# A change to a kernel

A Trainium2 kernel in raw Bass. Each change is traced through the code before it is run; then its result is given, and at the end why.

## The reference

~~~python
import numpy as np
import jax
import jax.numpy as jnp
def _softmax(x, axis=-1):
    return jax.nn.softmax(x, axis=axis)
def _gelu(x):
    return jax.nn.gelu(x, approximate=True)
def _silu(x):
    return jax.nn.silu(x)
def _sigmoid(x):
    return jax.nn.sigmoid(x)
def _layernorm(x, axis=-1, eps=1e-05):
    m = jnp.mean(x, axis=axis, keepdims=True)
    v = jnp.var(x, axis=axis, keepdims=True)
    return (x - m) / jnp.sqrt(v + eps)
def _scatter_add(tgt, idx, src, axis=0):
    return tgt.at[idx].add(src)
def _segment_sum(src, seg, n):
    return jax.ops.segment_sum(src, seg, n)
kernel_name = 'mk_adj_preln_d1_adj_r2_eeea70'
def setup_inputs(seed: int=0):
    np.random.seed(seed)
    _w = jnp.asarray
    def _rec_inputs():
        import jax
        import jax.numpy as jnp
        _gk = jax.random.key(seed)
        x = -0.0005207 + 1.001 * jax.random.normal(jax.random.fold_in(_gk, 1), (4096, 128), jnp.float32)
        _a = jax.random.bernoulli(jax.random.fold_in(_gk, 2), 0.00195312, (4096, 4096))
        adj = _a.astype(jnp.int32)
        return (x, adj)
    x, adj = _rec_inputs()
    def _L0_gnn_setup():
        import jax, jax.numpy as jnp
        import numpy as np
        ALPHA = 0.2
        MASK_VAL = -9000000000000000.0
        key = jax.random.key(seed)
        k1, k2, k3, k4 = jax.random.split(key, 4)
        N, Fin, Fout = (4096, 128, 128)
        h = jax.random.normal(k1, (N, Fin), dtype=jnp.float32)
        adj = jax.random.randint(k2, (N, N), 0, 2, dtype=jnp.int32)
        W = jax.random.normal(k3, (Fin, Fout), dtype=jnp.float32) * 0.06
        a = jax.random.normal(k4, (2 * Fout, 1), dtype=jnp.float32) * 0.06
        return {'h': h, 'adj': adj, 'W': W, 'a': a}
    _L0_gnn_all = _L0_gnn_setup()
    _L0_gnn_in = {k: v for k, v in _L0_gnn_all.items() if k in ('W', 'a')}
    del _L0_gnn_all
    return {'x': x, 'adj': adj, 'L0_gnn_W': _L0_gnn_in['W'], 'L0_gnn_a': _L0_gnn_in['a']}
def reference(x, adj, L0_gnn_W, L0_gnn_a):
    import jax
    import jax.numpy as jnp
    def _L0_gnn_ref(h, adj, W, a):
        import jax, jax.numpy as jnp
        import numpy as np
        ALPHA = 0.2
        MASK_VAL = -9000000000000000.0
        Fout = W.shape[1]
        Wh = h @ W
        a1, a2 = (a[:Fout, 0], a[Fout:, 0])
        e = (Wh @ a1)[:, None] + (Wh @ a2)[None, :]
        e = jnp.where(e > 0, e, ALPHA * e)
        e = jnp.where(adj > 0, e, MASK_VAL)
        attention = jax.nn.softmax(e, axis=1)
        h_prime = attention @ Wh
        return jax.nn.elu(h_prime)
    h = jnp.maximum(_layernorm(x, axis=-1), 0.0)
    x = x + _L0_gnn_ref(h, adj, L0_gnn_W, L0_gnn_a)
    return x
_drawn_inputs = setup_inputs
def setup_inputs(seed=0):
    import zlib
    import numpy as np
    out = dict(_drawn_inputs(seed))
    spreads = {}
    factors = {}
    for name, (base, spread) in spreads.items():
        noise = np.random.default_rng([zlib.crc32(name.encode()), seed]).standard_normal(out[name].shape)
        drawn = base * np.exp(spread * noise) if base else spread * noise
        out[name] = jnp.asarray(drawn.astype(out[name].dtype))
    for name, factor in factors.items():
        out[name] = (out[name] * factor).astype(out[name].dtype)
    return out
~~~

## The kernel

This version passes the check below.

~~~python
from contextlib import ExitStack
import math
import concourse.bass as bass
from concourse import mybir
ALU = mybir.AluOpType
ACT = mybir.ActivationFunctionType
AX = mybir.AxisListType
F32 = mybir.dt.float32
F16 = mybir.dt.float16
BF16 = mybir.dt.bfloat16
I32 = mybir.dt.int32
U32 = mybir.dt.uint32
U8 = mybir.dt.uint8
P = 128
Q4 = 4
GROUP = Q4 * P
EPS = 1e-5
ALPHA = 0.2
B = 1.0 - ALPHA
LOG_WEIGHT = 7.5 * math.log(2.0)
LOG_VALUE = 10.0 * math.log(2.0)
SEED = 2.0 ** -60
RING = 4
POOL_TILES = 2
def bass_graph_attention(nc: bass.Bass, x: bass.AP, adj: bass.AP, w: bass.AP, a: bass.AP, out: bass.AP):
    N, F = x.shape
    T = N // P
    G = N // GROUP
    CT = 8
    CHUNK = CT * P
    C = N // CHUNK
    H = G // RING
    STEPS = T // CT
    V = F + 1
    VP = V + 3
    LO, HI = 0, 1
    assert F == P and w.shape == (F, F) and T % CT == 0 and G % RING == 0 and STEPS >= 2
    x_v = x.rearrange("(g p q) f -> p g q f", p=P, q=Q4)
    out_v = out.rearrange("(g p q) f -> g p q f", p=P, q=Q4)
    adj_v = adj.rearrange("(r p q) (g j) -> g r p q j", p=P, q=Q4, j=GROUP)
    with ExitStack() as ctx:
        def sb(name, shape, dt):
            return ctx.enter_context(nc.sbuf_tensor(name, shape, dt))
        def ps(name, shape, dt):
            return ctx.enter_context(nc.psum_tensor(name, shape, dt))
        def sem(name):
            return ctx.enter_context(nc.semaphore(name))
        x_sb = sb("x_sb", [P, T, F], F32)
        raw = sb("raw", [P, RING, CT, GROUP], I32)
        mask = sb("mask", [P, RING, CT, GROUP], U8)
        words = sb("words", [P, RING, CHUNK], F32)
        g_row = sb("g_row", [P, N], F32)
        val = sb("val", [P, T, 2, VP], F16)
        h_t = sb("h_t", [P, N], F32)
        hn = sb("hn", [P, 2, CT, F], F32)
        v32 = sb("v32", [P, 2, CT, F], F32)
        w_sb = sb("w_sb", [P, F], F32)
        a_row = sb("a_row", [P, 2, F], F32)
        wa_prod = sb("wa_prod", [P, 2, F], F32)
        wa = sb("wa", [P, 2], F32)
        ident = sb("ident", [P, P], F32)
        ident_b = sb("ident_b", [P, P], BF16)
        seed_w = sb("seed_w", [P, P], BF16)
        log_weight = sb("log_weight", [P, 1], F32)
        log_value = sb("log_value", [P, 1], F32)
        step_bias = sb("step_bias", [P, 1], F32)
        minus_half = sb("minus_half", [P, CT], F32)
        stats = sb("stats", [P, T, 6], F32)
        mv = sb("mv", [P, T, 2], F32)
        var_eps = sb("var_eps", [P, T], F32)
        rstd = sb("rstd", [P, T], F32)
        nmr = sb("nmr", [P, T], F32)
        gq = sb("gq", [P, 2, T], F32)
        gq_hi = sb("gq_hi", [P, 2, T], F32)
        gq_word = sb("gq_word", [P, 2, T], F32)
        dv = sb("dv", [P, T], F32)
        h_sums = sb("h_sums", [P, 2 * STEPS], F32)
        h_sum = sb("h_sum", [P, 1], F32)
        mean32 = sb("mean32", [P, 3, V], F32)
        mean_hl = sb("mean_hl", [P, 2, 3, V], F16)
        acc_sb = sb("acc_sb", [P, 3, 3, V], F32)
        rz = sb("rz", [P, 3, 3], F32)
        hp = sb("hp", [P, CT, F], F32)
        neg = sb("neg", [P, CT, F], F32)
        pos = sb("pos", [P, CT, F], F32)
        res = sb("res", [P, CT, F], F32)
        acc = ps("acc", [P, 3, 512], F32)
        mask_t = ps("mask_t", [P, 2, 2, 512], F32)
        f_ps = ps("f_ps", [P, 512], F32)
        words_h = words[:].bitcast(F16).rearrange("p s (i e) -> p s i e", e=2)
        gq_word_h = gq_word[:].bitcast(F16).rearrange("p u (t e) -> p u t e", e=2)
        mask_pairs = mask[:].bitcast(BF16).rearrange("p s t (j h) -> p s t j h", h=2)
        maskt_pairs = mask_t[:].bitcast(BF16)
        maskt_bytes = mask_t[:].bitcast(U8).rearrange("p s h (i e) -> p s h i e", e=2)
        def acc_of(t):
            return acc[:, t // 3, (t % 3) * V:(t % 3 + 1) * V]
        x_in = [sem(f"x_in{k}") for k in range(STEPS)]
        w_in = sem("w_in")
        raw_in = [sem(f"raw_in{s}") for s in range(RING)]
        pool_bytes = sem("pool_bytes")
        act_bytes = sem("act_bytes")
        turned = sem("turned")
        words_ready = sem("words_ready")
        words_free = sem("words_free")
        acc_free = sem("acc_free")
        ident_ready = sem("ident_ready")
        consts = sem("consts")
        dve_chain = sem("dve_chain")
        var_ready = sem("var_ready")
        rstd_ready = sem("rstd_ready")
        hn_ready = sem("hn_ready")
        wa_ready = sem("wa_ready")
        ht_ps = sem("ht_ps")
        ht_ready = sem("ht_ready")
        f_ready = sem("f_ready")
        wh_ps = sem("wh_ps")
        exps_ready = sem("exps_ready")
        word_ready = sem("word_ready")
        v32_ready = sem("v32_ready")
        vh_ready = sem("vh_ready")
        vl_ready = sem("vl_ready")
        z_ready = sem("z_ready")
        grow_ps = sem("grow_ps")
        grow_ready = sem("grow_ready")
        hsum_ready = sem("hsum_ready")
        mean_ps = sem("mean_ps")
        mean_ready = sem("mean_ready")
        rz_ready = sem("rz_ready")
        hp_ready = sem("hp_ready")
        neg_ready = sem("neg_ready")
        pos_ready = sem("pos_ready")
        ex_ready = sem("ex_ready")
        sum_ready = sem("sum_ready")
        res_ready = sem("res_ready")
        out_done = sem("out_done")
        block = ctx.enter_context(nc.Block())
        @block.sync
        def _(sp):
            for k in range(STEPS):
                sp.dma_start(x_sb[:, k * CT:(k + 1) * CT, :].rearrange("p (g q) f -> p g q f", q=Q4),
                             x_v[:, 2 * k:2 * k + 2]).then_inc(x_in[k], 16)
                if k == 0:
                    sp.dma_start(w_sb[:], w).then_inc(w_in, 16)
                    sp.dma_start(a_row[:], a.rearrange("(k f) o -> o k f", k=2).broadcast_to([P, 2, F])).then_inc(w_in, 16)
            def load(c, g, s):
                for r in range(2):
                    sp.dma_start(raw[:, s, r * Q4:(r + 1) * Q4],
                                 adj_v[bass.ds(g, 1), bass.ds(c * 2 + r, 1)].rearrange("o r p q j -> (o r p) q j")
                                 ).then_inc(raw_in[s], 16)
            with sp.Fori(0, C) as c:
                with sp.Fori(0, H) as h:
                    for s in range(RING):
                        sp.wait_ge(pool_bytes, (c * H + h) * RING + s + 1)
                        sp.wait_ge(act_bytes, (c * H + h) * RING + s + 1)
                        load(c, h * RING + s, s)
            sp.wait_ge(out_done, 16 * 2 * C)
        @block.gpsimd
        def _(pool):
            nc.gpsimd.memset(ident[:], 0.0).then_inc(ident_ready, 1)
            pool.wait_ge(ident_ready, 1)
            nc.gpsimd.affine_select(out=ident[:], in_=ident[:], compare_op=ALU.not_equal, fill=1.0, base=0,
                                    pattern=[[-1, P]], channel_multiplier=1).then_inc(ident_ready, 1)
            pool.wait_ge(ident_ready, 2)
            nc.gpsimd.tensor_copy(ident_b[:], ident[:]).then_inc(ident_ready, 1)
            nc.gpsimd.memset(seed_w[:], SEED / P).then_inc(consts, 1)
            pool.sem_inc(pool_bytes, RING)
            pool.sem_inc(act_bytes, RING)
            pool.sem_inc(hp_ready, 1)
            for k in range(STEPS):
                t0 = k * CT
                pool.wait_ge(var_ready, k + 1)
                nc.gpsimd.tensor_tensor(rstd[:, t0:t0 + CT], var_eps[:, t0:t0 + CT], minus_half[:], ALU.pow).then_inc(rstd_ready, 1)
            for k in range(STEPS):
                t0 = k * CT
                pool.wait_ge(vh_ready, k + 1)
                nc.gpsimd.tensor_tensor(val[:, t0:t0 + CT, 0 + 1, 0:F], v32[:, k % 2], val[:, t0:t0 + CT, 0, 0:F],
                                        ALU.subtract).then_inc(vl_ready, 1)
            def to_bytes(c, h):
                for s in range(RING):
                    pool.wait_ge(raw_in[s], (c * H + h + 1) * 32)
                    pool.wait_ge(turned, (c * H + h) * RING + s + 1)
                    pool.nop(nofuse=True)
                    nc.gpsimd.tensor_scalar(mask[:, s, 0:POOL_TILES], raw[:, s, 0:POOL_TILES], 0, None,
                                            ALU.is_gt).then_inc(pool_bytes, 1)
            def tail(c):
                pool.wait_ge(rz_ready, c + 1)
                for b in range(3):
                    n = min(3, CT - 3 * b)
                    last = nc.gpsimd.tensor_tensor(hp[:, 3 * b:3 * b + n], acc_sb[:, b, 0:n, 0:F],
                                                   rz[:, b, 0:n].unsqueeze(2).broadcast_to([P, n, F]), ALU.mult)
                last.then_inc(hp_ready, 1)
                pool.wait_ge(hp_ready, c + 2)
                pool.nop(nofuse=True)
                nc.gpsimd.tensor_scalar(neg[:], hp[:], 0.0, None, ALU.min).then_inc(neg_ready, 1)
                pool.wait_ge(pos_ready, c + 1)
                nc.gpsimd.tensor_tensor(pos[:], pos[:], x_sb[:, bass.ds(c * CT, CT)], ALU.add).then_inc(sum_ready, 1)
            with pool.Fori(0, H) as h:
                to_bytes(0, h)
            with pool.Fori(1, C) as c:
                to_bytes(c, 0)
                tail(c - 1)
                for h in range(1, H):
                    to_bytes(c, h)
            pool.drain().then_inc(pool_bytes, 1)
            tail(C - 1)
        @block.scalar
        def _(act):
            act.sem_inc(acc_free, 3)
            act.wait_ge(consts, 4)
            for k in range(STEPS):
                t0 = k * CT
                for b in range(2):
                    act.wait_ge(ht_ps, 2 * k + b + 1)
                    nc.scalar.activation(h_t[:, t0 * P + b * 512:t0 * P + (b + 1) * 512], mask_t[:, k % 2, b, :], ACT.Relu,
                                         accum_out=h_sums[:, 2 * k + b:2 * k + b + 1]).then_inc(ht_ready, 1)
                act.wait_ge(f_ready, k + 1)
                f1, f2 = (f_ps[:, 0:2 * CT].rearrange("p (t u) -> p t u", u=2)[:, :, u] for u in range(2))
                nc.scalar.activation(gq[:, 0, t0:t0 + CT], f1, ACT.Exp, scale=-B, bias=log_weight[:, 0:1]).then_inc(exps_ready, 1)
                nc.scalar.activation(gq[:, 1, t0:t0 + CT], f2, ACT.Exp, scale=B, bias=log_weight[:, 0:1]).then_inc(exps_ready, 1)
                nc.scalar.activation(dv[:, t0:t0 + CT], f2, ACT.Exp, scale=ALPHA, bias=log_value[:, 0:1]).then_inc(exps_ready, 1)
                for b in range(2):
                    act.wait_ge(grow_ps, 2 * k + b + 1)
                    nc.scalar.copy(g_row[:, t0 * P + b * 512:t0 * P + (b + 1) * 512], mask_t[:, k % 2, b, :]).then_inc(grow_ready, 1)
                act.wait_ge(v32_ready, 2 * k + 2)
                nc.scalar.copy(val[:, t0:t0 + CT, 0, 0:F], v32[:, k % 2]).then_inc(vh_ready, 1)
            def to_bytes(c, h):
                for s in range(RING):
                    act.wait_ge(raw_in[s], (c * H + h + 1) * 32)
                    act.wait_ge(turned, (c * H + h) * RING + s + 1)
                    nc.scalar.activation(mask[:, s, POOL_TILES:CT], raw[:, s, POOL_TILES:CT], ACT.Sigmoid, scale=64.0,
                                         bias=step_bias[:, 0:1]).then_inc(act_bytes, 1)
            def tail(c):
                act.wait_ge(words_free, RING + (c + 1) * G * Q4)
                act.wait_ge(hp_ready, c + 1)
                for b in range(3):
                    nc.scalar.copy(acc_sb[:, b], acc[:, b, 0:3 * V].rearrange("p (t v) -> p t v", v=V)).then_inc(acc_free, 1)
                act.wait_ge(hp_ready, c + 2)
                nc.scalar.activation(pos[:], hp[:], ACT.Relu).then_inc(pos_ready, 1)
                act.wait_ge(neg_ready, c + 1)
                nc.scalar.activation(neg[:], neg[:], ACT.Exp).then_inc(ex_ready, 1)
            def store(c):
                act.wait_ge(res_ready, c + 1)
                for r in range(2):
                    act.dma_start(out_v[bass.ds(2 * c + r, 1)].rearrange("o p q f -> (o p) q f"),
                                  res[:, r * Q4:(r + 1) * Q4]).then_inc(out_done, 16)
            with act.Fori(0, H) as h:
                to_bytes(0, h)
            with act.Fori(1, C) as c:
                to_bytes(c, 0)
                tail(c - 1)
                store(c - 1)
                for h in range(1, H):
                    to_bytes(c, h)
                act.wait_ge(out_done, 32 * c)
            act.drain().then_inc(act_bytes, 1)
            tail(C - 1)
            store(C - 1)
        @block.vector
        def _(dve):
            links = [0]
            def link(ins):
                links[0] += 1
                ins.then_inc(dve_chain, 1)
                dve.wait_ge(dve_chain, links[0])
            dve.sem_inc(words_ready, Q4)
            nc.vector.memset(log_weight[:], LOG_WEIGHT).then_inc(consts, 1)
            nc.vector.memset(log_value[:], LOG_VALUE).then_inc(consts, 1)
            nc.vector.memset(step_bias[:], -32.0).then_inc(consts, 1)
            link(nc.vector.memset(minus_half[:], -0.5))
            def moments(k):
                dve.wait_ge(x_in[k], 16)
                for t in range(k * CT, (k + 1) * CT):
                    last = nc.vector.bn_stats(stats[:, t, :], x_sb[:, t, :])
                link(last)
                for t in range(k * CT, (k + 1) * CT):
                    last = nc.vector.bn_aggr(mv[:, t, :], stats[:, t, :])
                link(last)
                nc.vector.tensor_scalar(var_eps[:, k * CT:(k + 1) * CT], mv[:, k * CT:(k + 1) * CT, 1], EPS, None,
                                        ALU.add).then_inc(var_ready, 1)
            def normalise(k):
                dve.wait_ge(rstd_ready, k + 1)
                tt = slice(k * CT, (k + 1) * CT)
                link(nc.vector.scalar_tensor_tensor(nmr[:, tt], mv[:, tt, 0], -1.0, rstd[:, tt], ALU.mult, ALU.mult))
                if k >= 2:
                    dve.wait_ge(ht_ps, 2 * k - 2)
                for i in range(CT):
                    t = k * CT + i
                    last = nc.vector.tensor_scalar(hn[:, k % 2, i], x_sb[:, t], rstd[:, t:t + 1], nmr[:, t:t + 1],
                                                   ALU.mult, ALU.add)
                last.then_inc(hn_ready, 1)
            def make_words(k):
                tt = slice(k * CT, (k + 1) * CT)
                dve.wait_ge(exps_ready, 3 * k + 3)
                link(nc.vector.tensor_scalar(gq_hi[:, :, tt].bitcast(U32), gq[:, :, tt].bitcast(U32), 0xFFFFE000, None,
                                             ALU.bitwise_and))
                nc.vector.tensor_copy(gq_word_h[:, :, tt, HI], gq_hi[:, :, tt]).then_inc(word_ready, 1)
                nc.vector.tensor_tensor(gq_word_h[:, :, tt, LO], gq[:, :, tt], gq_hi[:, :, tt], ALU.subtract).then_inc(word_ready, 1)
                link(nc.vector.tensor_copy(val[:, tt, 0, F], dv[:, tt]))
                nc.vector.tensor_tensor(val[:, tt, 1, F], dv[:, tt], val[:, tt, 0, F], ALU.subtract).then_inc(z_ready, 1)
            def weigh(k):
                if k >= 2:
                    dve.wait_ge(vl_ready, k - 1)
                for b in range(2):
                    dve.wait_ge(wh_ps, 2 * k + b + 1)
                    t0 = k * CT + b * Q4
                    nc.vector.tensor_tensor(v32[:, k % 2, b * Q4:(b + 1) * Q4], acc[:, b, :].rearrange("p (t f) -> p t f", f=F),
                                            dv[:, t0:t0 + Q4].unsqueeze(2).broadcast_to([P, Q4, F]), ALU.mult
                                            ).then_inc(v32_ready, 1)
            moments(0)
            dve.wait_ge(w_in, 32)
            link(nc.vector.tensor_tensor(wa_prod[:], a_row[:], w_sb[:].unsqueeze(1).broadcast_to([P, 2, F]), ALU.mult))
            nc.vector.tensor_reduce(wa[:], wa_prod[:], AX.X, ALU.add).then_inc(wa_ready, 1)
            normalise(0)
            for k in range(STEPS):
                if k + 1 < STEPS:
                    moments(k + 1)
                    normalise(k + 1)
                make_words(k)
                weigh(k)
            dve.wait_ge(ht_ready, 2 * STEPS)
            nc.vector.tensor_reduce(h_sum[:], h_sums[:], AX.X, ALU.add).then_inc(hsum_ready, 1)
            dve.wait_ge(mean_ps, 1)
            link(nc.vector.memset(mean32[:], 2.0 ** 10))
            for b in range(3):
                last = nc.vector.tensor_scalar(mean32[:, b, 0:F], f_ps[:, 128:128 + F], 2.0 ** 10 / N, None, ALU.mult)
            link(last)
            link(nc.vector.tensor_copy(mean_hl[:, 0], mean32[:]))
            nc.vector.tensor_tensor(mean_hl[:, 1], mean32[:], mean_hl[:, 0], ALU.subtract).then_inc(mean_ready, 1)
            dve.wait_ge(grow_ready, 2 * STEPS)
            def weights(c, h, s):
                for q in range(Q4):
                    u = (c * H + h) * RING + s
                    if q == 0:
                        dve.wait_ge(turned, RING + u + 1)
                    dve.wait_ge(words_free, u * Q4 + q + 1)
                    nc.vector.scalar_tensor_tensor(words[:, q, :], g_row[:, bass.ds(c * CHUNK, CHUNK)],
                                                   gq_word[:, 1, bass.ds((h * RING + s) * Q4 + q, 1)],
                                                   maskt_bytes[:, s % 2, q // 2, :, q % 2], ALU.max, ALU.mult).then_inc(words_ready, 1)
            def reciprocals(c):
                dve.wait_ge(acc_free, 3 * (c + 2))
                nc.vector.reciprocal(rz[:], acc_sb[:, :, :, F]).then_inc(rz_ready, 1)
            def result(c):
                dve.wait_ge(ex_ready, c + 1)
                dve.wait_ge(sum_ready, c + 1)
                nc.vector.scalar_tensor_tensor(res[:], neg[:], -1.0, pos[:], ALU.add, ALU.add).then_inc(res_ready, 1)
            with dve.Fori(0, H) as h:
                for s in range(RING):
                    weights(0, h, s)
            with dve.Fori(1, C) as c:
                weights(c, 0, 0)
                reciprocals(c - 1)
                for s in range(1, RING):
                    weights(c, 0, s)
                result(c - 1)
                for h in range(1, H):
                    for s in range(RING):
                        weights(c, h, s)
            reciprocals(C - 1)
            result(C - 1)
        @block.tensor
        def _(pe):
            pe.sem_inc(turned, RING)
            pe.sem_inc(words_free, RING)
            pe.wait_ge(ident_ready, 3)
            def turn_x(k):
                pe.wait_ge(hn_ready, k + 1)
                if k >= 2:
                    pe.wait_ge(grow_ready, 2 * k - 2)
                for i in range(CT):
                    ins = nc.tensor.transpose(mask_t[:, k % 2, i // Q4, (i % Q4) * P:(i % Q4 + 1) * P], hn[:, k % 2, i], ident[:])
                    if i % Q4 == Q4 - 1:
                        ins.then_inc(ht_ps, 1)
            turn_x(0)
            for k in range(STEPS):
                if k + 1 < STEPS:
                    turn_x(k + 1)
                pe.wait_ge(wa_ready, 1)
                pe.wait_ge(ht_ready, 2 * k + 2)
                if k >= 1:
                    pe.wait_ge(exps_ready, 3 * k)
                for i in range(CT):
                    t = k * CT + i
                    last = nc.tensor.matmul(f_ps[:, 2 * i:2 * i + 2], h_t[:, t * P:(t + 1) * P], wa[:], start=True, stop=True)
                last.then_inc(f_ready, 1)
                for i in range(CT):
                    t = k * CT + i
                    if i % Q4 == 0 and k >= 1:
                        pe.wait_ge(v32_ready, 2 * k - 1 + i // Q4)
                    ins = nc.tensor.matmul(acc[:, i // Q4, (i % Q4) * P:(i % Q4 + 1) * P], h_t[:, t * P:(t + 1) * P], w_sb[:],
                                           start=True, stop=True)
                    if i % Q4 == Q4 - 1:
                        ins.then_inc(wh_ps, 1)
                pe.wait_ge(word_ready, 2 * k + 2)
                for i in range(CT):
                    t = k * CT + i
                    ins = nc.tensor.transpose(mask_t[:, k % 2, i // Q4, (i % Q4) * P:(i % Q4 + 1) * P],
                                              gq_word[:, 0, t:t + 1].broadcast_to([P, P]), ident[:])
                    if i % Q4 == Q4 - 1:
                        ins.then_inc(grow_ps, 1)
            pe.wait_ge(hsum_ready, 1)
            nc.tensor.matmul(f_ps[:, 128:128 + F], h_sum[:, 0:1].broadcast_to([P, P]), w_sb[:], start=True, stop=True).then_inc(mean_ps, 1)
            def turn(u, s):
                pe.wait_ge(pool_bytes, RING + u + 1)
                pe.wait_ge(act_bytes, RING + u + 1)
                for half in range(2):
                    for i in range(CT):
                        last = nc.tensor.transpose(maskt_pairs[:, s % 2, half, i * P:(i + 1) * P], mask_pairs[:, s, i, :, half],
                                                   ident_b[:])
                last.then_inc(turned, 1)
            pe.wait_ge(grow_ready, 2 * STEPS)
            turn(0, 0)
            pe.wait_ge(mean_ready, 1)
            pe.wait_ge(v32_ready, 2 * STEPS)
            pe.wait_ge(vl_ready, STEPS)
            pe.wait_ge(z_ready, STEPS)
            with pe.Fori(0, C) as c:
                for b in range(3):
                    pe.wait_ge(acc_free, 3 * c + b + 1)
                    for e in range(2):
                        nc.tensor.matmul(acc[:, b, 0:3 * V], seed_w[:], mean_hl[:, e].rearrange("p t v -> p (t v)"),
                                         start=(e == 0), stop=False, skip_group_check=True)
                with pe.Fori(0, H) as h:
                    for s in range(RING):
                        u = (c * H + h) * RING + s
                        pe.wait_ge(words_ready, (u + 1) * Q4)
                        turn(u + 1, (s + 1) % RING)
                        for q in range(Q4):
                            pe.wait_ge(words_ready, (u + 1) * Q4 + q + 1)
                            tile = (h * RING + s) * Q4 + q
                            for t in range(CT):
                                for part, e in ((HI, 0), (HI, 1), (LO, 0)):
                                    last = nc.tensor.matmul(acc_of(t), words_h[:, q, t * P:(t + 1) * P, part],
                                                            val[:, bass.ds(tile, 1), e, 0:V].rearrange("p o v -> p (o v)"),
                                                            start=False, stop=False, skip_group_check=True)
                            last.then_inc(words_free, 1)
_INS = ['x', 'adj', 'L0_gnn_W', 'L0_gnn_a']
_OUTS = [((4096, 128), 'float32')]
def kernel(**inputs):
    import numpy as _np
    import concourse.bacc as _bacc
    from concourse import mybir as _mybir
    from concourse.bass_utils import run_bass_kernel_spmd as _run
    nc = _bacc.Bacc("TRN2", target_bir_lowering=False, num_devices=1)
    arrays, args = {}, []
    for name in _INS:
        a = _np.ascontiguousarray(inputs[name])
        arrays[f"in_{name}_dram"] = a
        args.append(nc.dram_tensor(f"in_{name}_dram", a.shape, _mybir.dt.from_np(a.dtype), kind="ExternalInput").ap())
    for i, (shape, dtype) in enumerate(_OUTS):
        dt = _mybir.dt.from_np(_np.dtype(dtype))
        args.append(nc.dram_tensor(f"out_{i}_dram", shape, dt, kind="ExternalOutput").ap())
    bass_graph_attention(nc, *args)
    r = _run(nc, [arrays], core_ids=[0])
    got = tuple(r.results[0][f"out_{i}_dram"] for i in range(len(_OUTS)))
    return got[0]
~~~

## The check

Each version is built for the chip and then run in the instruction-level simulator with its race detector on. The run must end, and the outputs must be finite and agree with the reference within bounds. A version can fail by a data race, a semaphore race, a deadlock, NaN or inf, wrong values, a read of memory that it has not written, or a refusal by the build. The simulator fills memory that was never written with NaN and refuses most reads of bytes that still belong to an earlier tile.

## Change 1, to the kernel above

~~~diff
--- before.py
+++ after.py
@@ -21,6 +21,7 @@
 LOG_VALUE = 10.0 * math.log(2.0)
 SEED = 2.0 ** -60
 RING = 4
+DVE_HN, ACT_HN, POOL_HN = range(0, 4), range(4, 6), range(6, 8)
 POOL_TILES = 2
 def bass_graph_attention(nc: bass.Bass, x: bass.AP, adj: bass.AP, w: bass.AP, a: bass.AP, out: bass.AP):
     N, F = x.shape
@@ -33,6 +34,9 @@
     STEPS = T // CT
     V = F + 1
     VP = V + 3
+    BT = 3
+    SLOTS = 3 * BT
+    W2 = F + 2
     LO, HI = 0, 1
     assert F == P and w.shape == (F, F) and T % CT == 0 and G % RING == 0 and STEPS >= 2
     x_v = x.rearrange("(g p q) f -> p g q f", p=P, q=Q4)
@@ -54,10 +58,9 @@
         h_t = sb("h_t", [P, N], F32)
         hn = sb("hn", [P, 2, CT, F], F32)
         v32 = sb("v32", [P, 2, CT, F], F32)
-        w_sb = sb("w_sb", [P, F], F32)
+        w_sb = sb("w_sb", [P, W2], F32)
         a_row = sb("a_row", [P, 2, F], F32)
         wa_prod = sb("wa_prod", [P, 2, F], F32)
-        wa = sb("wa", [P, 2], F32)
         ident = sb("ident", [P, P], F32)
         ident_b = sb("ident_b", [P, P], BF16)
         seed_w = sb("seed_w", [P, P], BF16)
@@ -70,10 +73,10 @@
         var_eps = sb("var_eps", [P, T], F32)
         rstd = sb("rstd", [P, T], F32)
         nmr = sb("nmr", [P, T], F32)
-        gq = sb("gq", [P, 2, T], F32)
-        gq_hi = sb("gq_hi", [P, 2, T], F32)
-        gq_word = sb("gq_word", [P, 2, T], F32)
-        dv = sb("dv", [P, T], F32)
+        gq = sb("gq", [P, 2, STEPS * SLOTS], F32)
+        gq_hi = sb("gq_hi", [P, 2, STEPS * SLOTS], F32)
+        gq_word = sb("gq_word", [P, 2, STEPS * SLOTS], F32)
+        dv = sb("dv", [P, STEPS * SLOTS], F32)
         h_sums = sb("h_sums", [P, 2 * STEPS], F32)
         h_sum = sb("h_sum", [P, 1], F32)
         mean32 = sb("mean32", [P, 3, V], F32)
@@ -83,17 +86,20 @@
         hp = sb("hp", [P, CT, F], F32)
         neg = sb("neg", [P, CT, F], F32)
         pos = sb("pos", [P, CT, F], F32)
-        res = sb("res", [P, CT, F], F32)
         acc = ps("acc", [P, 3, 512], F32)
         mask_t = ps("mask_t", [P, 2, 2, 512], F32)
-        f_ps = ps("f_ps", [P, 512], F32)
+        spread = ps("spread", [P, 512], F32)
         words_h = words[:].bitcast(F16).rearrange("p s (i e) -> p s i e", e=2)
         gq_word_h = gq_word[:].bitcast(F16).rearrange("p u (t e) -> p u t e", e=2)
         mask_pairs = mask[:].bitcast(BF16).rearrange("p s t (j h) -> p s t j h", h=2)
         maskt_pairs = mask_t[:].bitcast(BF16)
         maskt_bytes = mask_t[:].bitcast(U8).rearrange("p s h (i e) -> p s h i e", e=2)
         def acc_of(t):
-            return acc[:, t // 3, (t % 3) * V:(t % 3 + 1) * V]
+            return acc[:, t // BT, (t % BT) * V:(t % BT + 1) * V]
+        def projected(b, n):
+            return acc[:, b, 0:n * W2].rearrange("p (t f) -> p t f", f=W2)
+        def of_step(k, n=CT):
+            return slice(k * SLOTS, k * SLOTS + n)
         x_in = [sem(f"x_in{k}") for k in range(STEPS)]
         w_in = sem("w_in")
         raw_in = [sem(f"raw_in{s}") for s in range(RING)]
@@ -108,11 +114,14 @@
         dve_chain = sem("dve_chain")
         var_ready = sem("var_ready")
         rstd_ready = sem("rstd_ready")
-        hn_ready = sem("hn_ready")
+        nmr_ready = sem("nmr_ready")
+        hn_dve = sem("hn_dve")
+        hn_act = sem("hn_act")
+        hn_pool = sem("hn_pool")
         wa_ready = sem("wa_ready")
         ht_ps = sem("ht_ps")
         ht_ready = sem("ht_ready")
-        f_ready = sem("f_ready")
+        pad_ready = sem("pad_ready")
         wh_ps = sem("wh_ps")
         exps_ready = sem("exps_ready")
         word_ready = sem("word_ready")
@@ -120,7 +129,7 @@
         vh_ready = sem("vh_ready")
         vl_ready = sem("vl_ready")
         z_ready = sem("z_ready")
-        grow_ps = sem("grow_ps")
+        spread_ps = sem("spread_ps")
         grow_ready = sem("grow_ready")
         hsum_ready = sem("hsum_ready")
         mean_ps = sem("mean_ps")
@@ -140,7 +149,7 @@
                 sp.dma_start(x_sb[:, k * CT:(k + 1) * CT, :].rearrange("p (g q) f -> p g q f", q=Q4),
                              x_v[:, 2 * k:2 * k + 2]).then_inc(x_in[k], 16)
                 if k == 0:
-                    sp.dma_start(w_sb[:], w).then_inc(w_in, 16)
+                    sp.dma_start(w_sb[:, 0:F], w).then_inc(w_in, 16)
                     sp.dma_start(a_row[:], a.rearrange("(k f) o -> o k f", k=2).broadcast_to([P, 2, F])).then_inc(w_in, 16)
             def load(c, g, s):
                 for r in range(2):
@@ -166,15 +175,25 @@
             pool.sem_inc(pool_bytes, RING)
             pool.sem_inc(act_bytes, RING)
             pool.sem_inc(hp_ready, 1)
+            def inverse_deviation(k):
+                tt = slice(k * CT, (k + 1) * CT)
+                pool.wait_ge(var_ready, k + 1)
+                nc.gpsimd.tensor_tensor(rstd[:, tt], var_eps[:, tt], minus_half[:], ALU.pow).then_inc(rstd_ready, 1)
+                pool.wait_ge(nmr_ready, k + 1)
+                if k >= 2:
+                    pool.wait_ge(ht_ps, 2 * k - 2)
+                for i in POOL_HN:
+                    t = k * CT + i
+                    last = nc.gpsimd.tensor_scalar(hn[:, k % 2, i], x_sb[:, t], rstd[:, t:t + 1], nmr[:, t:t + 1], ALU.mult, ALU.add)
+                last.then_inc(hn_pool, 1)
+            inverse_deviation(0)
+            inverse_deviation(1)
             for k in range(STEPS):
-                t0 = k * CT
-                pool.wait_ge(var_ready, k + 1)
-                nc.gpsimd.tensor_tensor(rstd[:, t0:t0 + CT], var_eps[:, t0:t0 + CT], minus_half[:], ALU.pow).then_inc(rstd_ready, 1)
-            for k in range(STEPS):
-                t0 = k * CT
+                tt = slice(k * CT, (k + 1) * CT)
                 pool.wait_ge(vh_ready, k + 1)
-                nc.gpsimd.tensor_tensor(val[:, t0:t0 + CT, 0 + 1, 0:F], v32[:, k % 2], val[:, t0:t0 + CT, 0, 0:F],
-                                        ALU.subtract).then_inc(vl_ready, 1)
+                nc.gpsimd.tensor_tensor(val[:, tt, 1, 0:F], v32[:, k % 2], val[:, tt, 0, 0:F], ALU.subtract).then_inc(vl_ready, 1)
+                if k + 2 < STEPS:
+                    inverse_deviation(k + 2)
             def to_bytes(c, h):
                 for s in range(RING):
                     pool.wait_ge(raw_in[s], (c * H + h + 1) * 32)
@@ -207,22 +226,48 @@
         def _(act):
             act.sem_inc(acc_free, 3)
             act.wait_ge(consts, 4)
+            def normalise(k):
+                act.wait_ge(nmr_ready, k + 1)
+                if k >= 2:
+                    act.wait_ge(ht_ps, 2 * k - 2)
+                for i in ACT_HN:
+                    t = k * CT + i
+                    last = nc.scalar.activation(hn[:, k % 2, i], x_sb[:, t], ACT.Identity, scale=rstd[:, t:t + 1], bias=nmr[:, t:t + 1])
+                last.then_inc(hn_act, 1)
+            def activations(k):
+                for b in range(2):
+                    c0 = k * CHUNK + b * GROUP
+                    act.wait_ge(ht_ps, 2 * k + b + 1)
+                    nc.scalar.activation(h_t[:, c0:c0 + GROUP], mask_t[:, k % 2, b, :], ACT.Relu,
+                                         accum_out=h_sums[:, 2 * k + b:2 * k + b + 1]).then_inc(ht_ready, 1)
+            def exponentials(k):
+                act.wait_ge(wh_ps, 3 * k + 3)
+                f1, f2 = (acc[:, :, 0:BT * W2].rearrange("p b (t f) -> p b t f", f=W2)[:, :, :, F + u] for u in range(2))
+                ss = of_step(k, SLOTS)
+                for row, f, scale, bias in ((dv[:, ss], f2, ALPHA, log_value), (gq[:, 0, ss], f1, -B, log_weight),
+                                            (gq[:, 1, ss], f2, B, log_weight)):
+                    nc.scalar.activation(row.rearrange("p (b t) -> p b t", t=BT), f, ACT.Exp, scale=scale,
+                                         bias=bias[:, 0:1]).then_inc(exps_ready, 1)
+            def spread_out(k, b):
+                c0 = k * CHUNK + b * GROUP
+                act.wait_ge(spread_ps, 2 * k + b + 1)
+                nc.scalar.copy(g_row[:, c0:c0 + GROUP], spread[:]).then_inc(grow_ready, 1)
+            act.wait_ge(pad_ready, 1)
+            normalise(0)
+            normalise(1)
+            activations(0)
             for k in range(STEPS):
-                t0 = k * CT
-                for b in range(2):
-                    act.wait_ge(ht_ps, 2 * k + b + 1)
-                    nc.scalar.activation(h_t[:, t0 * P + b * 512:t0 * P + (b + 1) * 512], mask_t[:, k % 2, b, :], ACT.Relu,
-                                         accum_out=h_sums[:, 2 * k + b:2 * k + b + 1]).then_inc(ht_ready, 1)
-                act.wait_ge(f_ready, k + 1)
-                f1, f2 = (f_ps[:, 0:2 * CT].rearrange("p (t u) -> p t u", u=2)[:, :, u] for u in range(2))
-                nc.scalar.activation(gq[:, 0, t0:t0 + CT], f1, ACT.Exp, scale=-B, bias=log_weight[:, 0:1]).then_inc(exps_ready, 1)
-                nc.scalar.activation(gq[:, 1, t0:t0 + CT], f2, ACT.Exp, scale=B, bias=log_weight[:, 0:1]).then_inc(exps_ready, 1)
-                nc.scalar.activation(dv[:, t0:t0 + CT], f2, ACT.Exp, scale=ALPHA, bias=log_value[:, 0:1]).then_inc(exps_ready, 1)
-                for b in range(2):
-                    act.wait_ge(grow_ps, 2 * k + b + 1)
-                    nc.scalar.copy(g_row[:, t0 * P + b * 512:t0 * P + (b + 1) * 512], mask_t[:, k % 2, b, :]).then_inc(grow_ready, 1)
-                act.wait_ge(v32_ready, 2 * k + 2)
-                nc.scalar.copy(val[:, t0:t0 + CT, 0, 0:F], v32[:, k % 2]).then_inc(vh_ready, 1)
+                exponentials(k)
+                if k >= 1:
+                    spread_out(k - 1, 1)
+                if k + 1 < STEPS:
+                    activations(k + 1)
+                spread_out(k, 0)
+                act.wait_ge(v32_ready, 3 * k + 3)
+                nc.scalar.copy(val[:, k * CT:(k + 1) * CT, 0, 0:F], v32[:, k % 2]).then_inc(vh_ready, 1)
+                if k + 2 < STEPS:
+                    normalise(k + 2)
+            spread_out(STEPS - 1, 1)
             def to_bytes(c, h):
                 for s in range(RING):
                     act.wait_ge(raw_in[s], (c * H + h + 1) * 32)
@@ -235,23 +280,23 @@
                 for b in range(3):
                     nc.scalar.copy(acc_sb[:, b], acc[:, b, 0:3 * V].rearrange("p (t v) -> p t v", v=V)).then_inc(acc_free, 1)
                 act.wait_ge(hp_ready, c + 2)
+                act.wait_ge(res_ready, c + 1)
                 nc.scalar.activation(pos[:], hp[:], ACT.Relu).then_inc(pos_ready, 1)
                 act.wait_ge(neg_ready, c + 1)
                 nc.scalar.activation(neg[:], neg[:], ACT.Exp).then_inc(ex_ready, 1)
             def store(c):
-                act.wait_ge(res_ready, c + 1)
+                act.wait_ge(res_ready, c + 2)
                 for r in range(2):
                     act.dma_start(out_v[bass.ds(2 * c + r, 1)].rearrange("o p q f -> (o p) q f"),
-                                  res[:, r * Q4:(r + 1) * Q4]).then_inc(out_done, 16)
+                                  x_sb[:, bass.ds(c * CT + r * Q4, Q4)]).then_inc(out_done, 16)
             with act.Fori(0, H) as h:
                 to_bytes(0, h)
             with act.Fori(1, C) as c:
                 to_bytes(c, 0)
                 tail(c - 1)
-                store(c - 1)
                 for h in range(1, H):
                     to_bytes(c, h)
-                act.wait_ge(out_done, 32 * c)
+                store(c - 1)
             act.drain().then_inc(act_bytes, 1)
             tail(C - 1)
             store(C - 1)
@@ -266,7 +311,9 @@
             nc.vector.memset(log_weight[:], LOG_WEIGHT).then_inc(consts, 1)
             nc.vector.memset(log_value[:], LOG_VALUE).then_inc(consts, 1)
             nc.vector.memset(step_bias[:], -32.0).then_inc(consts, 1)
+            nc.vector.memset(acc[:, :, (BT - 1) * W2 + F:BT * W2], 0.0).then_inc(pad_ready, 1)
             link(nc.vector.memset(minus_half[:], -0.5))
+            dve.sem_inc(res_ready, 1)
             def moments(k):
                 dve.wait_ge(x_in[k], 16)
                 for t in range(k * CT, (k + 1) * CT):
@@ -280,53 +327,59 @@
             def normalise(k):
                 dve.wait_ge(rstd_ready, k + 1)
                 tt = slice(k * CT, (k + 1) * CT)
-                link(nc.vector.scalar_tensor_tensor(nmr[:, tt], mv[:, tt, 0], -1.0, rstd[:, tt], ALU.mult, ALU.mult))
+                nc.vector.scalar_tensor_tensor(nmr[:, tt], mv[:, tt, 0], -1.0, rstd[:, tt], ALU.mult, ALU.mult).then_inc(nmr_ready, 1)
+                dve.wait_ge(nmr_ready, k + 1)
                 if k >= 2:
                     dve.wait_ge(ht_ps, 2 * k - 2)
-                for i in range(CT):
+                for i in DVE_HN:
                     t = k * CT + i
-                    last = nc.vector.tensor_scalar(hn[:, k % 2, i], x_sb[:, t], rstd[:, t:t + 1], nmr[:, t:t + 1],
-                                                   ALU.mult, ALU.add)
-                last.then_inc(hn_ready, 1)
+                    last = nc.vector.tensor_scalar(hn[:, k % 2, i], x_sb[:, t], rstd[:, t:t + 1], nmr[:, t:t + 1], ALU.mult, ALU.add)
+                last.then_inc(hn_dve, 1)
             def make_words(k):
-                tt = slice(k * CT, (k + 1) * CT)
+                tt, ss = slice(k * CT, (k + 1) * CT), of_step(k)
                 dve.wait_ge(exps_ready, 3 * k + 3)
-                link(nc.vector.tensor_scalar(gq_hi[:, :, tt].bitcast(U32), gq[:, :, tt].bitcast(U32), 0xFFFFE000, None,
+                link(nc.vector.tensor_scalar(gq_hi[:, :, ss].bitcast(U32), gq[:, :, ss].bitcast(U32), 0xFFFFE000, None,
                                              ALU.bitwise_and))
-                nc.vector.tensor_copy(gq_word_h[:, :, tt, HI], gq_hi[:, :, tt]).then_inc(word_ready, 1)
-                nc.vector.tensor_tensor(gq_word_h[:, :, tt, LO], gq[:, :, tt], gq_hi[:, :, tt], ALU.subtract).then_inc(word_ready, 1)
-                link(nc.vector.tensor_copy(val[:, tt, 0, F], dv[:, tt]))
-                nc.vector.tensor_tensor(val[:, tt, 1, F], dv[:, tt], val[:, tt, 0, F], ALU.subtract).then_inc(z_ready, 1)
+                nc.vector.tensor_copy(gq_word_h[:, :, ss, HI], gq_hi[:, :, ss]).then_inc(word_ready, 1)
+                nc.vector.tensor_tensor(gq_word_h[:, :, ss, LO], gq[:, :, ss], gq_hi[:, :, ss], ALU.subtract).then_inc(word_ready, 1)
+                link(nc.vector.tensor_copy(val[:, tt, 0, F], dv[:, ss]))
+                nc.vector.tensor_tensor(val[:, tt, 1, F], dv[:, ss], val[:, tt, 0, F], ALU.subtract).then_inc(z_ready, 1)
             def weigh(k):
+                dve.wait_ge(exps_ready, 3 * k + 1)
                 if k >= 2:
                     dve.wait_ge(vl_ready, k - 1)
-                for b in range(2):
-                    dve.wait_ge(wh_ps, 2 * k + b + 1)
-                    t0 = k * CT + b * Q4
-                    nc.vector.tensor_tensor(v32[:, k % 2, b * Q4:(b + 1) * Q4], acc[:, b, :].rearrange("p (t f) -> p t f", f=F),
-                                            dv[:, t0:t0 + Q4].unsqueeze(2).broadcast_to([P, Q4, F]), ALU.mult
+                for b in range(3):
+                    n = min(BT, CT - b * BT)
+                    i0 = k * SLOTS + b * BT
+                    nc.vector.tensor_tensor(v32[:, k % 2, b * BT:b * BT + n], projected(b, n)[:, :, 0:F],
+                                            dv[:, i0:i0 + n].unsqueeze(2).broadcast_to([P, n, F]), ALU.mult
                                             ).then_inc(v32_ready, 1)
             moments(0)
+            normalise(0)
             dve.wait_ge(w_in, 32)
-            link(nc.vector.tensor_tensor(wa_prod[:], a_row[:], w_sb[:].unsqueeze(1).broadcast_to([P, 2, F]), ALU.mult))
-            nc.vector.tensor_reduce(wa[:], wa_prod[:], AX.X, ALU.add).then_inc(wa_ready, 1)
-            normalise(0)
+            link(nc.vector.tensor_tensor(wa_prod[:], a_row[:], w_sb[:, 0:F].unsqueeze(1).broadcast_to([P, 2, F]), ALU.mult))
+            nc.vector.tensor_reduce(w_sb[:, F:W2], wa_prod[:], AX.X, ALU.add).then_inc(wa_ready, 1)
+            moments(1)
+            normalise(1)
             for k in range(STEPS):
-                if k + 1 < STEPS:
-                    moments(k + 1)
-                    normalise(k + 1)
+                weigh(k)
                 make_words(k)
-                weigh(k)
+                if k + 2 < STEPS:
+                    moments(k + 2)
+                    normalise(k + 2)
             dve.wait_ge(ht_ready, 2 * STEPS)
             nc.vector.tensor_reduce(h_sum[:], h_sums[:], AX.X, ALU.add).then_inc(hsum_ready, 1)
             dve.wait_ge(mean_ps, 1)
             link(nc.vector.memset(mean32[:], 2.0 ** 10))
             for b in range(3):
-                last = nc.vector.tensor_scalar(mean32[:, b, 0:F], f_ps[:, 128:128 + F], 2.0 ** 10 / N, None, ALU.mult)
+                last = nc.vector.tensor_scalar(mean32[:, b, 0:F], spread[:, 0:F], 2.0 ** 10 / N, None, ALU.mult)
             link(last)
             link(nc.vector.tensor_copy(mean_hl[:, 0], mean32[:]))
             nc.vector.tensor_tensor(mean_hl[:, 1], mean32[:], mean_hl[:, 0], ALU.subtract).then_inc(mean_ready, 1)
             dve.wait_ge(grow_ready, 2 * STEPS)
+            def slot_of(h, s, q):
+                per_step = CT // Q4
+                return (h * (RING // per_step) + s // per_step) * SLOTS + s % per_step * Q4 + q
             def weights(c, h, s):
                 for q in range(Q4):
                     u = (c * H + h) * RING + s
@@ -334,7 +387,7 @@
                         dve.wait_ge(turned, RING + u + 1)
                     dve.wait_ge(words_free, u * Q4 + q + 1)
                     nc.vector.scalar_tensor_tensor(words[:, q, :], g_row[:, bass.ds(c * CHUNK, CHUNK)],
-                                                   gq_word[:, 1, bass.ds((h * RING + s) * Q4 + q, 1)],
+                                                   gq_word[:, 1, bass.ds(slot_of(h, s, q), 1)],
                                                    maskt_bytes[:, s % 2, q // 2, :, q % 2], ALU.max, ALU.mult).then_inc(words_ready, 1)
             def reciprocals(c):
                 dve.wait_ge(acc_free, 3 * (c + 2))
@@ -342,7 +395,7 @@
             def result(c):
                 dve.wait_ge(ex_ready, c + 1)
                 dve.wait_ge(sum_ready, c + 1)
-                nc.vector.scalar_tensor_tensor(res[:], neg[:], -1.0, pos[:], ALU.add, ALU.add).then_inc(res_ready, 1)
+                nc.vector.scalar_tensor_tensor(x_sb[:, bass.ds(c * CT, CT)], neg[:], -1.0, pos[:], ALU.add, ALU.add).then_inc(res_ready, 1)
             with dve.Fori(0, H) as h:
                 for s in range(RING):
                     weights(0, h, s)
@@ -363,42 +416,49 @@
             pe.sem_inc(words_free, RING)
             pe.wait_ge(ident_ready, 3)
             def turn_x(k):
-                pe.wait_ge(hn_ready, k + 1)
+                pe.wait_ge(hn_dve, k + 1)
+                pe.wait_ge(hn_act, k + 1)
+                pe.wait_ge(hn_pool, k + 1)
                 if k >= 2:
-                    pe.wait_ge(grow_ready, 2 * k - 2)
+                    pe.wait_ge(ht_ready, 2 * k - 2)
                 for i in range(CT):
                     ins = nc.tensor.transpose(mask_t[:, k % 2, i // Q4, (i % Q4) * P:(i % Q4 + 1) * P], hn[:, k % 2, i], ident[:])
                     if i % Q4 == Q4 - 1:
                         ins.then_inc(ht_ps, 1)
-            turn_x(0)
-            for k in range(STEPS):
-                if k + 1 < STEPS:
-                    turn_x(k + 1)
-                pe.wait_ge(wa_ready, 1)
+            def project(k):
                 pe.wait_ge(ht_ready, 2 * k + 2)
                 if k >= 1:
                     pe.wait_ge(exps_ready, 3 * k)
                 for i in range(CT):
-                    t = k * CT + i
-                    last = nc.tensor.matmul(f_ps[:, 2 * i:2 * i + 2], h_t[:, t * P:(t + 1) * P], wa[:], start=True, stop=True)
-                last.then_inc(f_ready, 1)
-                for i in range(CT):
-                    t = k * CT + i
-                    if i % Q4 == 0 and k >= 1:
-                        pe.wait_ge(v32_ready, 2 * k - 1 + i // Q4)
-                    ins = nc.tensor.matmul(acc[:, i // Q4, (i % Q4) * P:(i % Q4 + 1) * P], h_t[:, t * P:(t + 1) * P], w_sb[:],
-                                           start=True, stop=True)
-                    if i % Q4 == Q4 - 1:
+                    t, b = k * CT + i, i // BT
+                    if i % BT == 0 and k >= 1:
+                        pe.wait_ge(v32_ready, 3 * k - 2 + b)
+                    ins = nc.tensor.matmul(projected(b, BT)[:, i % BT], h_t[:, t * P:(t + 1) * P], w_sb[:], start=True, stop=True)
+                    if i % BT == BT - 1 or i == CT - 1:
                         ins.then_inc(wh_ps, 1)
+            def spread_words(k, b):
                 pe.wait_ge(word_ready, 2 * k + 2)
-                for i in range(CT):
-                    t = k * CT + i
-                    ins = nc.tensor.transpose(mask_t[:, k % 2, i // Q4, (i % Q4) * P:(i % Q4 + 1) * P],
-                                              gq_word[:, 0, t:t + 1].broadcast_to([P, P]), ident[:])
-                    if i % Q4 == Q4 - 1:
-                        ins.then_inc(grow_ps, 1)
+                if 2 * k + b >= 1:
+                    pe.wait_ge(grow_ready, 2 * k + b)
+                for q in range(Q4):
+                    i = k * SLOTS + b * Q4 + q
+                    last = nc.tensor.transpose(spread[:, q * P:(q + 1) * P], gq_word[:, 0, i:i + 1].broadcast_to([P, P]), ident[:])
+                last.then_inc(spread_ps, 1)
+            turn_x(0)
+            turn_x(1)
+            pe.wait_ge(wa_ready, 1)
+            pe.wait_ge(pad_ready, 1)
+            for k in range(STEPS):
+                project(k)
+                if k >= 1:
+                    spread_words(k - 1, 1)
+                spread_words(k, 0)
+                if k + 2 < STEPS:
+                    turn_x(k + 2)
+            spread_words(STEPS - 1, 1)
             pe.wait_ge(hsum_ready, 1)
-            nc.tensor.matmul(f_ps[:, 128:128 + F], h_sum[:, 0:1].broadcast_to([P, P]), w_sb[:], start=True, stop=True).then_inc(mean_ps, 1)
+            pe.wait_ge(grow_ready, 2 * STEPS)
+            nc.tensor.matmul(spread[:, 0:F], h_sum[:, 0:1].broadcast_to([P, P]), w_sb[:, 0:F], start=True, stop=True).then_inc(mean_ps, 1)
             def turn(u, s):
                 pe.wait_ge(pool_bytes, RING + u + 1)
                 pe.wait_ge(act_bytes, RING + u + 1)
@@ -407,10 +467,10 @@
                         last = nc.tensor.transpose(maskt_pairs[:, s % 2, half, i * P:(i + 1) * P], mask_pairs[:, s, i, :, half],
                                                    ident_b[:])
                 last.then_inc(turned, 1)
-            pe.wait_ge(grow_ready, 2 * STEPS)
+            pe.wait_ge(ht_ready, 2 * STEPS)
             turn(0, 0)
             pe.wait_ge(mean_ready, 1)
-            pe.wait_ge(v32_ready, 2 * STEPS)
+            pe.wait_ge(v32_ready, 3 * STEPS)
             pe.wait_ge(vl_ready, STEPS)
             pe.wait_ge(z_ready, STEPS)
             with pe.Fori(0, C) as c:
~~~

### Trace

1. Hunks in order (T=32, STEPS=4, C=4, H=2, CT=8, V=129, W2=130, SLOTS=9).
- The `hn` tiles are split: DVE 0-3, ACT 4-5, Pool 6-7.
- `w_sb` widens to 130 columns and absorbs `wa`; `gq`, `gq_hi`, `gq_word`, `dv` get 36 slots; `res` goes; `f_ps` becomes `spread`.
- Helpers `projected`, `of_step`; semaphores `nmr_ready`, `hn_dve`, `hn_act`, `hn_pool`, `pad_ready`, `spread_ps`.
- SP loads `w` into `w_sb[:, 0:F]`.
- Pool: `inverse_deviation` interleaved with the `val` low part.
- ACT: `normalise`, `activations`, `exponentials` (reads `acc`), `spread_out`; new `res_ready` waits; stores from `x_sb`; the in-loop `out_done` wait goes.
- DVE: memset of `acc` pad columns; `res_ready` preset; `weigh` before `make_words`; `slot_of`; `result` writes `x_sb`.
- PE: `project`, `spread_words`, mean matmul into `spread`, new final waits.

2. Space and operands. PSUM: `acc` 3 banks, `mask_t` 4, `spread` 1, total 8. `projected(b, 3)` spans 390 fp32 of 512. SBUF loses `res` (4 KiB) and gains under 200 bytes. The Pool `tensor_scalar` has SBUF operands only. The PSUM memset is fp32 on DVE, a 4-byte write. `weigh` takes one PSUM input.

3. Is every column of `acc` that `exponentials` reads written? It reads columns 128+u, 258+u, 388+u of each bank. `project` writes tiles 0-2 to bank 0, 3-5 to bank 1, 6-7 to bank 2 (columns 0:260). Bank 2, columns 388:390, gets no matmul; the memset covers `(BT - 1) * W2 + F` = 388 to 390. `start=True` clears bits, not data (the Trainium skill, "PSUM — Partial Sum Buffer"), so the zeros stay and slot 8 holds a finite exp(bias). Both PE and ACT wait `pad_ready` 1 before touching `acc`.

4. Slot indices. Row `(b t)` slot is b*3+t, equal to the tile index i for 0..7. `of_step(k)` takes 9k..9k+7. `spread_words` reads 9k+4b+q, at most 9k+7, written by `make_words`. `slot_of` gives (2h + s//2)*9 + (s%2)*4 + q; tile (4h+s)*4+q lies in step 2h+s//2 at position (s%2)*4+q. For h=1, s=3, q=3: tile 31, slot 27+7=34. The unwritten slot 8 of `gq_word` is never addressed.

5. `hn` and `mask_t`. All three writers of `hn[:, k % 2]` wait `ht_ps >= 2k-2` for k>=2, the end of `turn_x(k-2)`. `turn_x(k)` waits for the three `hn_*` counts and `ht_ready >= 2k-2`, which frees the `mask_t` slot; `grow` no longer uses it. ACT and Pool wait `nmr_ready`, raised after DVE saw `rstd_ready` and `x_in[k]`. `turn(0, 0)` waits `ht_ready` 8.

6. Prologue progress. DVE `normalise(0)` needs Pool `rstd(0)`, which needs only `var_ready` 1. Pool `inverse_deviation(1)` needs `moments(1)`, which follows on DVE. Trip 0: PE `project(0)` needs `ht_ready` 2 from `activations(0)`; ACT `exponentials(0)`, `activations(1)` (`ht_ps` 4, already issued), `spread_out(0,0)` after `make_words(0)`. DVE `moments(2)`, `normalise(2)` waits `rstd_ready` 3; Pool gets there after `vh_ready` 1, which ACT gives after `v32_ready` 3. `turn_x(2)` gets `hn_act` 3 from ACT `normalise(2)` at the end of trip 0. Trip 1: `project(1)` needs `ht_ready` 4, `exps_ready` 3, `v32_ready` 1,2,3. `spread_words(0,1)` needs `grow_ready` 1; `spread_words(1,0)` needs 2, from `spread_out(0,1)` after `exponentials(1)`. Trip 3 ends with `spread_words(3,1)` at `grow_ready` 7 and the mean matmul at 8. Each wait has a producer that comes earlier.

7. `spread`. Each write waits for the previous copy out (`grow_ready >= 2k+b`); DVE reads it after `mean_ps`. One user at a time.

8. `v32` and `val`. `weigh(k)` waits `vl_ready >= k-1`: Pool finished step k-2, after `vh_ready`, so both readers are done. PE rewrites bank b after `v32_ready >= 3k-2+b` and `exps_ready >= 3k`.

9. `weigh` against `exponentials`. `weigh(k)` opens with `dve.wait_ge(exps_ready, 3 * k + 1)`. ACT issues three activations: `dv` (count 3k+1), `gq[:, 0]` (3k+2), `gq[:, 1]` (3k+3). Each reads all three banks of `acc` on 128 partitions. The `dv` count implies `wh_ps >= 3k+3`, so the write-to-read order from PE holds. Does anything keep DVE's read of `projected(0, 3)` away from ACT's second and third reads? For k=0 DVE starts at count 1 while ACT runs the reads that raise 2 and 3; DVE waits for 3 only in `make_words`, after `weigh`. In the earlier code ACT read `f_ps` and DVE read `acc`, different banks. Now two engines read the same bank and quadrant unordered. The Trainium skill, "PSUM — Partial Sum Buffer", states that ScalarE-read with VectorE-read on one bank and quadrant collides, at disjoint columns too. This is a PSUM bank conflict in every step, with no line closing it.

10. Tail, `res_ready`. Preset 1; `result(c)` raises it to c+2. `tail(c)` waits c+1, so `result(c-1)` has read `pos` before the Relu rewrites it. `store(c)` waits c+2. Pool's read of `x_sb` tiles of chunk c precedes `result(c)` through `sum_ready`. Chunks of `x_sb` are disjoint, so stores never meet a later write.

11. `neg`. Pool writes `neg` in `tail(c)` after `rz_ready >= c+1` and `hp_ready`. `reciprocals(c)` follows `result(c-1)` on DVE, with linked `words_free` chains between them for middle trips; for c=3 the weights of h=1 lie between, and ACT's `tail(3)` waited `words_free` 4+128, after those words were produced and after `store(2)` waited `res_ready` 4. For c=1, `store(0)` waits `res_ready` 2 before `tail(1)` raises `acc_free`, so that wait orders it.

12. `out_done`. The in-loop wait is gone. The only wait is SP's for 16*2*4 = 128, the total of eight stores; only all increments meet it, so no partial count can satisfy it.

13. Preset increments. `dve.sem_inc(res_ready, 1)` comes from the same engine as later increments, and is issued long before `result(0)`; the first wait for 1 is met by it. `act.wait_ge(consts, 4)` is unchanged.

14. Weighing. Indices, space, progress and the tail close. The one open finding is step 9: ACT's second and third Exp reads of `acc` banks 0-2 are unordered against DVE's `weigh` reads, first in step k=0. The accesses are read against read, so the result depends on the check treating a bank shared by two engines as a conflict; the listed failure kinds include bank conflicts and the skill counts reads against reads. The forecast is a data race on `acc`.

Verdict before the run: it fails with a data race (chance of passing: 30 in 100).

### Result

The version failed with a data race.

~~~text
PsumBankConflict: PSUM bank conflict (core 0): DVE READ(acc) and the earlier Activation READ(acc) both use PSUM bank 0, partitions 0-31, and nothing orders them: the earlier instruction is Activation instruction #9 and engine DVE is only synchronized with Activation instructions through #7.
Prior Instruction I-355 : ACT Activation out=[dt.float32@gq_set+36:[[72, 128], [1, 9]]] in=[dt.float32@acc_set+129:[[1536, 128], [512, 3], [130, 3]], dt.float32@log_weight_set:[[1, 128], [1, 1]], 0.8, 0] func=ActivationFunctionType.Exp  update:S[exps_ready]++1
Current Instruction I-640 : DVE TensorTensor wait:S[exps_ready]>=1 out=[dt.float32@v32_set:[[2048, 128], [1, 384]]] in=[dt.float32@acc_set:[[1536, 128], [130, 3], [1, 128]], dt.float32@dv_set:[[36, 128], [1, 3], [0, 128]]] op=AluOpType.mult  update:S[v32_ready]++1
~~~

## Trying a fix

Step 9 found it. The message's pair is the `gq[:, 1]` Exp, scale 0.8, reading `acc_set+129`, and `weigh(0)`'s TensorTensor, which waits only for `exps_ready>=1`. DVE therefore covers Activation through #7, not #9. Waiting for `3 * k + 3` counts all three `acc` reads.

~~~diff
--- before.py
+++ after.py
@@ -346,5 +346,5 @@
                 nc.vector.tensor_tensor(val[:, tt, 1, F], dv[:, ss], val[:, tt, 0, F], ALU.subtract).then_inc(z_ready, 1)
             def weigh(k):
-                dve.wait_ge(exps_ready, 3 * k + 1)
+                dve.wait_ge(exps_ready, 3 * k + 3)
                 if k >= 2:
                     dve.wait_ge(vl_ready, k - 1)
~~~

Each `weigh(k)` now starts after all three Exp activations of its step, and the next ones follow `project(k + 1)`, which waits for `v32_ready`. The stronger wait makes no cycle: `exponentials(k)` needs only `wh_ps`, whose producers need earlier DVE work. Other users of `acc`, `spread` and `mask_t` look ordered. The remaining risk is a fault hidden behind this early stop, such as the padded slot or the late stores. Chance of passing: 88 in 100.

The patched version passed the check.

The run confirms that waiting for all three Exp reads ends the reported conflict and that no other fault stops the check; the patched version was not run on a chip. The patch cures the fault. It gives up the overlap of `weigh(k)` with the two `gq` activations of its step, which the change's count of `3 * k + 1` allowed, and keeps the rest of the change.

## Why change 1 failed

The deciding rule is the one from the Trainium skill, "PSUM — Partial Sum Buffer", that step 9 cites. Before the change, ACT's Exp read `f_ps`, another bank than `acc`, and `make_words(k)` with its wait for `3 * k + 3` came before `weigh(k)`. A chip would be harmed if the reads overlap: the skill reports status 1004 and wrong read data (not run).

The trace in hindsight. Step 9 decided it, with the right wait, counts, banks and rule. The failing run settles the doubt in step 14: the check does treat read against read on one bank as a conflict. The patched version's pass bears out that this was the one fault the check could find.

Step 11 is loose but its closing holds: `store(c-1)` waits for `res_ready` c+1 before `tail(c)` raises `acc_free`. Step 14 is false in "the listed failure kinds include bank conflicts": the check's list names a data race but no bank conflict, and the run reported the bank conflict as a data race.

To carry over. When a change moves one engine's PSUM input into banks that another engine reads, or swaps two stages on a queue, check that a wait orders the two engines' accesses to each bank and quadrant they share, one way or the other, reads against reads included. Where the second engine comes after, its wait must cover the first engine's last access there, not only the value it consumes.
